# A change to a kernel

A Trainium2 kernel in raw Bass. Each change is traced through the code before it is run; then its result is given, and at the end why.

## The inputs

From the reference program:

~~~python
kernel_name = 'mk_gnn_ffn_d2_gnn_r32_b489b9'
~~~

The reference program's inputs, by name, type and shape:

~~~text
x: float32 [3125, 256]
src: int32 [50000]
dst: int32 [50000]
L0_gnn_W_lin: float32 [256, 256]
L0_gnn_b_lin: float32 [256]
L0_gnn_W_gat: float32 [256, 256]
L0_gnn_attn_l: float32 [8, 32]
L0_gnn_attn_r: float32 [8, 32]
L0_gnn_gat_bias: float32 [256]
L0_ffn_W_fx: float32 [256, 512]
L0_ffn_b_fx: float32 [512]
L0_ffn_W_x: float32 [256, 512]
L0_ffn_b_x: float32 [512]
L0_ffn_W_slice: float32 [64, 64]
L0_ffn_b_slice: float32 [64]
L0_ffn_W_q: float32 [64, 64]
L0_ffn_W_k: float32 [64, 64]
L0_ffn_W_v: float32 [64, 64]
L0_ffn_W_out: float32 [512, 256]
L0_ffn_b_out: float32 [256]
L0_ffn_temperature: float32 [1, 8, 1, 1]
L1_gnn_W1: float32 [256, 512]
L1_gnn_b1: float32 [256]
L1_gnn_W2: float32 [256, 256]
L1_gnn_b2: float32 [256]
L1_gnn_w_ih: float32 [768, 256]
L1_gnn_w_hh: float32 [768, 256]
L1_gnn_b_ih: float32 [768]
L1_gnn_b_hh: float32 [768]
L1_gnn_gamma: float32 [256]
L1_gnn_beta: float32 [256]
L1_ffn_Wg: float32 [256, 8]
L1_ffn_bg: float32 [8]
L1_ffn_bias: float32 [8]
L1_ffn_W1: float32 [8, 256, 512]
L1_ffn_b1: float32 [8, 512]
L1_ffn_W2: float32 [8, 512, 256]
L1_ffn_b2: float32 [8, 256]
~~~

## The kernel

This version passes the check below. Parts that the changes do not touch are left out, as marked.

~~~python
from contextlib import ExitStack
import concourse.bass as bass
from concourse import mybir
from concourse.alu_op_type import AluOpType as ALU
ACT = mybir.ActivationFunctionType
F32 = mybir.dt.float32
I32 = mybir.dt.int32
AX = mybir.AxisListType.X
DVE, SP = mybir.EngineType.DVE, mybir.EngineType.SP
PE, ACTE = mybir.EngineType.PE, mybir.EngineType.Activation
P = 128
N = 3125
NT = -(-N // P)
NP = NT * P
TAIL = N - (NT - 1) * P
D = 256
# ... lines 17 to 26 left out
SH, SD = 8, 64
SI = SH * SD
PAIRS = SH // 2
NE, ED = 8, 512
EK = ED // P
U = 5
GROUPS = NT // U
BIG = 1.0e30
EPS = 1e-5
RW = 2 + 2 * H1
# ... lines 37 to 56 left out
    def sb(name, shape, dtype=F32):
        return ctx.enter_context(nc.sbuf_tensor(tag + name, shape, dtype))
    def sem(name):
        handle = nc.alloc_semaphore(name=tag + name)
        k.semaphores.append(handle)
        return handle
# ... lines 63 to 99 left out
def load_weights(k, sp, sem, pairs):
    for dst, src in pairs:
        sp.dma_start(dst, src).then_inc(sem, 16)
    return 16 * len(pairs)
# ... lines 104 to 107 left out
        self.placed, self.scattering, self.sent = sem("send_placed"), sem("scattering"), [sem("sent0"), sem("sent1")]
# ... lines 109 to 139 left out
def staggered(engine, stages):
    deepest = max(lag for _, lag in stages)
    first = deepest + 4 + (NT - deepest) % 4
# ... lines 143 to 153 left out
def row(v):
    return v.rearrange("(a d) -> a d", a=1)
def across(v):
    return row(v).to_broadcast([P, v.shape[0]])
def chunks(w):
    return w.rearrange("(c p) n -> p c n", p=P)
def setup(k):
    nc, t = k.nc, k.t
    ctx, sb, sem = phase(k)
    with ctx:
# ... lines 164 to 171 left out
        with nc.Block() as block:
# ... lines 173 to 188 left out
            def _(pool):
# ... lines 190 to 206 left out
                nc.gpsimd.affine_select(out=k.ident[:], in_=k.ident[:], compare_op=ALU.not_equal, fill=1.0,
                                        base=0, pattern=[[-1, P]], channel_multiplier=1).then_inc(made2, 1)
                nc.gpsimd.affine_select(out=k.tri_incl[:], in_=k.tri_incl[:], compare_op=ALU.is_ge, fill=0.0,
                                        base=0, pattern=[[1, P]], channel_multiplier=-1).then_inc(made2, 1)
                nc.gpsimd.affine_select(out=k.tri_strict[:], in_=k.tri_strict[:], compare_op=ALU.is_ge, fill=0.0,
                                        base=-1, pattern=[[1, P]], channel_multiplier=-1).then_inc(made2, 1)
                nc.gpsimd.affine_select(out=k.mask[:, NT - 1:NT], in_=k.mask[:, NT - 1:NT], compare_op=ALU.is_ge,
                                        fill=0.0, base=TAIL - 1, pattern=[[0, 1]],
                                        channel_multiplier=-1).then_inc(made2, 1)
# ... lines 216 to 236 left out
def sort_pass(k, shift, buckets):
    nc, t = k.nc, k.t
    ctx, sb, sem = phase(k)
    with ctx:
        bkt_i, bkt = sb("bucket_i", [P, EC], I32), sb("bucket", [P, EC])
        scan, part, pos = sb("scan", [P, EC]), sb("part", [P, EC]), sb("pos", [P, EC])
        counts, total, before = sb("counts", [P, P]), sb("total", [P, P]), sb("before", [P, P])
        sender = Sender(k, sb, sem)
        dve_step, source_set, counted, summed, placed, tallied, scanned, scattered, reloaded = (
# ... lines 246 to 309 left out
def edge_tables(k, sb, sem):
# ... lines 311 to 324 left out
        sem(s) for s in ("counted", "summed", "tiles_ready", "cum_ready", "grid_ready", "table_ready"))
    def number(pool):
# ... lines 327 to 329 left out
        step = Steps(dve, dve_step)
# ... lines 331 to 333 left out
        for n, (key, base, start, tile) in enumerate(((k.dst_i, k.base_dst, k.start_dst, k.tile_dst),
                                                      (k.src_i, k.base_src, k.start_src, k.tile_src))):
# ... lines 336 to 395 left out
def gat_tables(k):
    nc, t = k.nc, k.t
    ctx, sb, sem = phase(k)
    C = 2 * D + 2 * H1
    with ctx:
# ... lines 401 to 418 left out
        with nc.Block() as block:
# ... lines 420 to 442 left out
            def _(dve):
# ... lines 444 to 463 left out
                def leave(i, o):
                    bank, xsl = 2 + 2 * (o % 2), k.xs[:, bass.ts(i, D)]
# ... lines 466 to 538 left out
def gat_scores(k):
    nc, t = k.nc, k.t
    ctx, sb, sem = phase(k)
    W = 14
    with ctx:
        number, count, total = edge_tables(k, sb, sem)
# ... lines 545 to 554 left out
        landed = [sem("landed0"), sem("landed1")]
# ... lines 556 to 558 left out
        with nc.Block() as block:
# ... lines 560 to 586 left out
            def _(dve):
# ... lines 588 to 610 left out
                tail, head, first, final = (turned[:, n, :] for n in range(4))
                linked, reach, back, run, cin, cout = (line[:, n, :] for n in range(6))
# ... lines 613 to 648 left out
SLOTS = BATCH * BSETS
# ... lines 650 to 656 left out
def gat_edges(k):
    nc, t = k.nc, k.t
    ctx, sb, sem = phase(k)
    W = D + H1
    with ctx:
        acc = sb("acc", [P, NT * W])
        rec, rows = sb("rec", [P, SLOTS, RW], I32), sb("rows", [P, SLOTS, D])
# ... lines 664 to 673 left out
        placed, hot_made, hot_turned, hot_copied, expanded, scored, shifted, raised, weighted, exp_done, multiplied, added = (
            sem(s) for s in ("placed", "hot_made", "hot_turned", "hot_copied", "expanded", "scored", "shifted", "raised",
                             "weighted", "exp_done", "multiplied", "added"))
        with nc.Block() as block:
# ... lines 678 to 703 left out
            def _(dve):
# ... lines 705 to 797 left out
                base = step.n
                for i in range(NT):
                    a, xsl, y = acc3[:, i, 0:D], k.xs[:, bass.ts(i, D)], top[:, i % 2, :]
# ... lines 801 to 887 left out
def slice_attention(k):
    nc, t = k.nc, k.t
    ctx, sb, sem = phase(k)
    PD = 2 * SD
    with ctx:
# ... lines 893 to 908 left out
        token, norm = sb("token", [PD, PAIRS, PD]), sb("norm", [PD, PAIRS])
# ... lines 910 to 913 left out
        S = {n: sem(n) for n in (
            "loaded", "zeroed", "dve_step", "act_step", "stats_ready", "sqrt_ready", "fused", "copied", "bias_out",
            "bias_in", "w_ready", "normed", "turned", "turned_copied", "product", "scored", "raised", "weighed",
            "tokens", "soft_turned", "soft_kept", "fixed", "mid_pe", "mid_dve", "mid_act", "cut", "result",
            "added", "peaked", "summed")}
        HALVES = ((0, SD), (SD, PD))
        with nc.Block() as block:
# ... lines 921 to 943 left out
            def _(dve):
# ... lines 945 to 950 left out
                nc.vector.tensor_tensor(sl_row[:], k.ps[0:SH, 2, 0:SD], b_slice[:], ALU.add).then_inc(S["copied"], 1)
# ... lines 952 to 958 left out
                nc.vector.memset(token[:], 0.0).then_inc(S["fixed"], 1)
# ... lines 960 to 965 left out
                def norm_row(i, o):
                    if not isinstance(i, int) or i >= 4:
                        dve.wait_ge(S["turned"], i - 3)
                    nc.vector.tensor_scalar(xn[:, o, :], k.xs[:, bass.ts(i, D)], mv[:, 0, bass.ds(i, 1)],
                                            mv[:, 4, bass.ds(i, 1)], ALU.subtract, ALU.mult).then_inc(S["normed"], 1)
                def raise_scores(i, o):
# ... lines 972 to 982 left out
                    nc.vector.tensor_tensor(s3, s3, peak[:, o, :].unsqueeze(2).to_broadcast([P, SH, SD]),
                                            ALU.subtract).then_inc(S["raised"], 1)
                def divide(i, o):
                    s3 = soft[:, o, :].rearrange("p (h g) -> p h g", g=SD)
                    dve.wait_ge(S["weighed"], i + 1)
# ... lines 988 to 1037 left out
                with dve.Fori(0, GROUPS) as g:
                    for u in range(U):
                        i = g * U + u
                        dve.wait_ge(S["result"], i + 1)
                        xsl = k.xs[:, bass.ts(i, D)]
                        nc.vector.tensor_tensor(xsl, xsl, k.ps[:, u % 2, 0:D], ALU.add).then_inc(S["cut"], 1)
                        dve.wait_ge(S["cut"], NT + i + 1)
                        nc.vector.tensor_tensor(xsl, xsl, b_out[:], ALU.add).then_inc(S["added"], 1)
            @block.scalar
            def _(act):
                emit_sqrt(k, act, mv, S["stats_ready"], S["sqrt_ready"])
                def copy_turned(i, o):
# ... lines 1050 to 1052 left out
                    nc.scalar.copy(xt[:, o, :], k.ps[:, 0, 0:D]).then_inc(S["turned_copied"], 1)
                def exponents(i, o):
                    act.wait_ge(S["raised"], i + 1)
                    nc.scalar.activation(soft[:, o, :], soft[:, o, :], ACT.Exp).then_inc(S["weighed"], 1)
# ... lines 1057 to 1066 left out
                with act.Fori(0, GROUPS) as g:
                    for u in range(U):
                        i = g * U + u
                        act.wait_ge(S["result"], g * U)
# ... lines 1071 to 1073 left out
            def _(pe):
# ... lines 1075 to 1080 left out
                nc.tensor.matmul(k.ps[0:SH, 2, 0:SD], b_x[:], w_slice[:], start=True, stop=True).then_inc(S["fused"], 1)
# ... lines 1082 to 1146 left out
                with pe.Fori(0, GROUPS) as g:
                    for u in range(U):
                        i = g * U + u
                        pe.wait_ge(S["act_step"], i + 1)
                        pe.wait_ge(S["added"], i - 1 if u >= 2 else g * U)
# ... lines 1152 to 1155 left out
def message_tables(k):
    nc, t = k.nc, k.t
    ctx, sb, sem = phase(k)
    with ctx:
        w, b1 = sb("w", [P, KC, 2 * D]), sb("b1", [P, D])
# ... lines 1161 to 1167 left out
        with nc.Block() as block:
# ... lines 1169 to 1182 left out
            def _(dve):
# ... lines 1184 to 1186 left out
                def norm_row(i, o):
                    if not isinstance(i, int) or i >= 4:
                        dve.wait_ge(turned, i - 3)
                    nc.vector.tensor_scalar(xn[:, o, :], k.xs[:, bass.ts(i, D)], mv[:, 0, bass.ds(i, 1)],
                                            mv[:, 4, bass.ds(i, 1)], ALU.subtract, ALU.mult).then_inc(normed, 1)
# ... lines 1192 to 1199 left out
            def _(act):
                emit_sqrt(k, act, mv, stats_ready, sqrt_ready)
                def keep_turned(i, o):
# ... lines 1203 to 1205 left out
                    nc.scalar.copy(xt[:, o, :], k.ps[:, o % 2, 0:D]).then_inc(turned_copied, 1)
# ... lines 1207 to 1226 left out
def message_edges(k):
    nc, t = k.nc, k.t
    ctx, sb, sem = phase(k)
    W = D + 1
    with ctx:
        acc = k.sums
        rec, rows = sb("rec", [P, SLOTS, 2], I32), sb("rows", [P, SLOTS, D])
# ... lines 1234 to 1239 left out
        placed, hot_made, hot_turned, hot_copied, expanded, raised, silu_done, multiplied, added, prepared = (
            sem(s) for s in ("placed", "hot_made", "hot_turned", "hot_copied", "expanded", "raised", "silu_done", "multiplied",
                             "added", "prepared"))
        with nc.Block() as block:
            @block.sync
            def _(sp):
                with sp.Fori(0, BODIES) as g:
                    for part in range(SLOTS // 8):
                        _, start = nc.values_load_multi_w_load_instructions(
                            k.start_src[0:1, bass.ds(g * SLOTS + part * 8, 8)], engines=(SP,), min_val=0, max_val=EP)
                        for n in range(8):
                            s = part * 8 + n
                            sp.wait_ge(raised, g * BSETS + s // BATCH + 1)
                            sp.dma_start(rec[:, s, :], t["rec_src"][bass.ds(start[n], P), :]).then_inc(rec_landed[s], 16)
            @block.gpsimd
            def _(pool):
                with pool.Fori(0, BODIES) as g:
                    for s in range(SLOTS):
                        pool.wait_ge(rec_landed[s], 16 * (g + 1))
                        pool.sem_inc(started, 1)
                        nc.gpsimd.indirect_dma_start(
                            rows[:, s, :], None, t["msg_rows"][:, :],
                            bass.IndirectOffsetOnAxis(ap=rec[:, s, 0:1], axis=0)).then_inc(row_landed[s], 16)
            @block.vector
            def _(dve):
                dve.sem_inc(raised, BSETS)
# ... lines 1266 to 1268 left out
                def find_places(g, c):
# ... lines 1270 to 1272 left out
                    nc.vector.tensor_tensor(places[:, c % 2, :], rec[:, s0:s0 + BATCH, 1].bitcast(F32),
                                            k.base_src[:, bass.ds(B * BATCH, BATCH)], ALU.subtract).then_inc(placed, 1)
# ... lines 1275 to 1282 left out
                def add_rows(g, c):
# ... lines 1284 to 1294 left out
                    last.then_inc(raised, 1)
# ... lines 1296 to 1332 left out
            def _(act):
# ... lines 1334 to 1340 left out
                def body(g, first, last):
                    if first:
                        copy_turned(0, 0)
                    for c in range(BSETS):
# ... lines 1345 to 1348 left out
                        act.wait_ge(raised, g * BSETS + c + 1 + BSETS)
# ... lines 1350 to 1353 left out
            def _(pe):
# ... lines 1355 to 1363 left out
                def expand(g, c, tile):
                    B = g * BSETS + c
                    pe.wait_ge(hot_copied, B + 1)
                    pe.wait_ge(raised, B + BSETS)
# ... lines 1368 to 1398 left out
def gated_update(k):
    nc, t = k.nc, k.t
    ctx, sb, sem = phase(k)
    W, G = D + 1, 3 * D
    FR = mybir.dt.float32r
    with ctx:
        w_hh, w_ih = sb("w_hh", [P, KC, G]), sb("w_ih", [P, KC, G])
        w2, b2 = sb("w2", [P, KC, D]), sb("b2", [P, KC])
# ... lines 1407 to 1411 left out
        inv, full = sb("inv", [P, NT]), sb("full", [P, NT])
# ... lines 1413 to 1422 left out
        S = {n: sem(n) for n in names}
        sums3 = k.sums[:].rearrange("p (i c) -> p i c", c=W)
        outv = k.new_rows
        with nc.Block() as block:
# ... lines 1427 to 1435 left out
            def _(pool):
# ... lines 1437 to 1441 left out
                nc.gpsimd.tensor_tensor(w_hh_l[:], w_hh[:], w_hh_h[:].bitcast(F32), ALU.subtract).then_inc(S["w_split"], 1)
                def add_beta(i, o):
                    pool.wait_ge(S["normed"], i + 1)
                    pool.sem_inc(S["adding"], 1)
                    xsl = k.xs[:, bass.ts(i, D)]
                    nc.gpsimd.tensor_tensor(xsl, xsl, beta[:], ALU.add)
                staggered(pool, [(add_beta, 0)])
                with pool.Fori(0, GROUPS) as g:
                    pool.wait_ge(S["layer_normed"], g + 1)
                    pool.sem_inc(S["adding"], 1)
# ... lines 1452 to 1456 left out
            def _(dve):
# ... lines 1458 to 1466 left out
                for n in range(2 * KC):
                    cols = slice(0, 2 * D) if n % 2 == 0 else slice(2 * D, G)
                    dve.wait_ge(S["w_high"], n + 1)
                    nc.vector.tensor_tensor(w_in_l[:, n // 2, cols], k.ps[:, n, 0:cols.stop - cols.start],
                                            w_in_h[:, n // 2, cols].bitcast(F32), ALU.subtract).then_inc(S["w_ready"], 1)
                dve.wait_ge(S["w_high"], 2 * KC + 1)
                nc.vector.tensor_tensor(bias_l[:], bias[:], bias_h[:].bitcast(F32), ALU.subtract).then_inc(S["w_ready"], 1)
# ... lines 1474 to 1483 left out
                def low_part(i, slot):
                    o = slot % 2
                    dve.wait_ge(S["turned_copied"], i + 1)
                    nc.vector.tensor_tensor(both_l[:, o, :, :], k.ps[:, o, :].rearrange("p (a b) -> p a b", b=P),
                                            both_h[:, o, :, :].bitcast(F32), ALU.subtract).then_inc(S["halved"], 1)
                def update(i, slot):
# ... lines 1490 to 1504 left out
                    nc.vector.tensor_scalar(outv[:, bass.ts(i, D)], new[:, o, :], 1.0, None,
                                            ALU.mult).then_inc(S["finished"], 1)
                staggered(dve, [(prepare, 0), (low_part, 1), (update, 2)])
                dve.wait_ge(S["finished"], NT)
# ... lines 1509 to 1516 left out
                with dve.Fori(0, GROUPS) as g:
                    dve.wait_ge(S["times_gamma"], g + 1)
                    for u in range(U):
                        xsl = k.xs[:, bass.ts(g * U + u, D)]
                        last = nc.vector.tensor_tensor(xsl, xsl, outv[:, bass.ts(g * U + u, D)], ALU.add)
                    last.then_inc(S["residual_added"], 1)
                dve.wait_ge(S["residual_added"], GROUPS)
            @block.scalar
            def _(act):
                emit_sqrt(k, act, mv, S["stats_ready"], S["sqrt_ready"])
                act.wait_ge(S["fused"], 1)
                for n in range(2 * KC):
                    cols = slice(0, 2 * D) if n % 2 == 0 else slice(2 * D, G)
                    nc.scalar.copy(w_in_h[:, n // 2, cols], k.ps[:, n, 0:cols.stop - cols.start]).then_inc(S["w_high"], 1)
                act.wait_ge(S["bias_whole"], 2)
                nc.scalar.copy(bias_h[:], bias[:]).then_inc(S["w_high"], 1)
                def copy_turned(i, slot):
# ... lines 1534 to 1538 left out
                    nc.scalar.copy(ones_t[:, o, :], k.ps[0:3, 6, 0:P]).then_inc(S["turned_copied"], 1)
                def gates(i, slot):
                    o = slot % 2
                    act.wait_ge(S["product"], i + 1)
                    if not isinstance(i, int) or i >= 2:
                        act.wait_ge(S["finished"], i - 1)
# ... lines 1545 to 1550 left out
            def _(pe):
# ... lines 1552 to 1577 left out
                def products(i, slot):
# ... lines 1579 to 1583 left out
                    def product(out, parts, cols, bias_cols):
                        first = True
                        for at, w_h, w_l in parts:
                            for c in range(KC):
                                x_h, x_l = both_h[:, o, at + c, :], both_l[:, o, at + c, :]
                                for x, w in ((x_h, w_h), (x_h, w_l), (x_l, w_h)):
                                    nc.tensor.matmul(out, x, w[:, c, cols], start=first, stop=False)
                                    first = False
# ... lines 1592 to 1598 left out
GS = 2 * P
EG = 2 * N // GS + NE
EG = EG + (-EG) % 4
SLOT_TILES = 2 * EG
assert EG % 4 == 0 and 2 * SLOT_TILES <= 512 and SLOT_TILES <= P
def grouped(engine, one):
    for n in range(4):
        one(n, n, 0)
    with engine.Fori(1, EG // 4 - 1) as q:
        for n in range(4):
            one(q * 4 + n, n, q)
    for n in range(EG - 4, EG):
        one(n, n % 4, EG // 4 - 1)
def experts(k):
    nc, t = k.nc, k.t
# ... lines 1614 to 1627 stand in the diff
        best = sb("best", [P, 6, NT])
        ends = sb("ends", [P, 6, NE])
        ends_i = sb("ends_i", [P, NE], I32)
        who = sb("who", [1, EG + 4], I32)
        spot_i, part_i = sb("spot_i", [P, 2 * NT], I32), sb("part_i", [P, 2, 2 * NT], I32)
        spot_f = sb("spot_f", [P, 2, 2 * NT])
        value = sb("value", [P, 2, 2 * NT])
# ... lines 1635 to 1641 stand in the diff
        y = sb("y", [P, 2, 2, D])
        spare = rows[:].rearrange("p s u d -> p (s u d)")
        HOTS, HIGHS = 2 * B5 * P, B5 * SLOT_TILES
        low_hot = spare[:, 0:HOTS].rearrange("p (b n c) -> p b n c", b=2, n=B5)
        high_hot = spare[:, HOTS:HOTS + HIGHS].rearrange("p (n c) -> p n c", n=B5)
# ... lines 1647 to 1662 stand in the diff
        with nc.Block() as block:
# ... lines 1664 to 1740 stand in the diff
                emit_norm(k, dve, st, mv, S["stats_ready"], S["sqrt_ready"], step)
                step(nc.vector.tensor_scalar(rank[:], k.iota[:, 0:NE], -1.0, float(NE), ALU.mult, ALU.add))
                def norm_row(i, o):
                    if not isinstance(i, int) or i >= 4:
                        dve.wait_ge(S["turned"], i - 3)
                        dve.wait_ge(stored[o], (i - o) * 4)
# ... lines 1747 to 1754 stand in the diff
                def same(v):
                    return v[:].unsqueeze(1).to_broadcast([P, NT, NE])
                step(nc.vector.tensor_tensor(logit[:], k.ps[:, 7, 0:NT * NE].rearrange("p (i e) -> p i e", e=NE),
                                             same(b_gate), ALU.add))
                step(nc.vector.tensor_tensor(logit[:], logit[:], same(g_bias), ALU.add))
                for hot, top in ((one, best[:, 0, :]), (two, best[:, 1, :])):
                    step(nc.vector.tensor_reduce(top, logit[:], AX, ALU.max))
                    step(nc.vector.tensor_tensor(eq[:], logit[:], spread(top), ALU.is_equal))
                    step(nc.vector.tensor_tensor(eq[:], eq[:], same(rank), ALU.mult))
# ... lines 1764 to 1768 left out
                nc.vector.tensor_tensor(best[:, 3, :], best[:, 1, :], best[:, 0, :], ALU.subtract).then_inc(S["gap"], 1)
                step(nc.vector.tensor_tensor(eq[:], one[:], two[:], ALU.add))
                nc.vector.tensor_tensor(eq[:], eq[:], spread(k.mask[:]), ALU.mult).then_inc(S["chosen"], 1)
                dve.wait_ge(S["gap_exp"], 1)
                step(nc.vector.tensor_scalar(best[:, 4, :], best[:, 3, :], 1.0, None, ALU.add))
                step(nc.vector.reciprocal(best[:, 4, :], best[:, 4, :]))
# ... lines 1775 to 1781 stand in the diff
                count, upto, groups, group_end, shift = (ends[:, n, :] for n in range(5))
                step(nc.vector.tensor_copy(cum, total))
                step(nc.vector.tensor_reduce(count, cum, AX, ALU.add))
                step(nc.vector.tensor_tensor_scan(cum.rearrange("p e i -> p (e i)"), k.ones_e[:, 0:NT * NE],
                                                  cum.rearrange("p e i -> p (e i)"), 0.0, ALU.mult, ALU.add))
                step(nc.vector.tensor_copy(upto, cum[:, :, NT - 1]))
                step(nc.vector.tensor_tensor(cum, cum, total, ALU.subtract))
                step(nc.vector.tensor_scalar(groups, count, float(GS - 1), None, ALU.add))
# ... lines 1790 to 1802 left out
                nc.vector.tensor_copy(who[:, 0:EG], slot_f[0:1, 0, 0:EG]).then_inc(S["experts_known"], 1)
# ... lines 1804 to 1814 left out
                for b in range(2 * NT // B5):
                    cols = slice(b * B5, (b + 1) * B5)
# ... lines 1817 to 1820 left out
                    step(nc.vector.tensor_tensor(high_hot, iota_h[:].unsqueeze(1).to_broadcast([P, B5, SLOT_TILES]),
                                                 spot_f[:, 1, cols].unsqueeze(2).to_broadcast([P, B5, SLOT_TILES]),
                                                 ALU.is_equal))
                    for v in range(2):
                        last = nc.vector.tensor_tensor(
                            moving[b % 2][:, :, v, :], high_hot,
                            value[:, v, cols].unsqueeze(2).to_broadcast([P, B5, SLOT_TILES]), ALU.mult)
                    last.then_inc(S["list_made"], 1)
                    dve.wait_ge(S["list_made"], b + 1)
                dve.wait_ge(S["listed"], 1)
# ... lines 1831 to 1844 stand in the diff
                                            x_h[:, s % 2].bitcast(F32), ALU.subtract).then_inc(S["x_low"], 1)
                def low_weights(g, s):
                    e = expert_of(DVE, g)
                    dve.wait_ge(S["w1_high"], g + 1)
                    nc.vector.tensor_tensor(
                        now_l[:, s % 2].rearrange("p c n -> p (c n)"),
                        w1[:].rearrange("p e c n -> p (e c n)")[:, bass.ds(e * (KC * ED), KC * ED)],
                        now_h[:, s % 2].rearrange("p c n -> p (c n)").bitcast(F32), ALU.subtract).then_inc(S["w1_low"], 1)
                def low_hidden(g, s):
# ... lines 1854 to 1865 stand in the diff
                        dve.wait_ge(S["based"], 2 * g + (u + 1))
                        nc.vector.tensor_scalar(y[:, s % 2, u, :], y[:, s % 2, u, :], slot_w[:, bass.ds(g * 2 + u, 1)],
                                                None, ALU.mult).then_inc(S["weighed"], 1)
                def one_group(g, s, q):
                    if not isinstance(g, int) or g < EG - 1:
                        low_rows(g + 1, s + 1)
# ... lines 1872 to 1882 stand in the diff
                def keep_turned(i, o):
                    act.wait_ge(S["turned"], i + 1)
                    if not isinstance(i, int) or i >= 4:
# ... lines 1886 to 1897 stand in the diff
                        act.wait_ge(S["hidden"], EK * (g - 1))
                    nc.scalar.copy(x_h[:, s % 2], k.ps[:, s % 2, :].rearrange("p (c n) -> p c n", n=GS)).then_inc(
                        S["x_high"], 1)
                def high_weights(g, s):
                    e = expert_of(ACTE, g)
                    if not isinstance(g, int) or g >= 2:
                        act.wait_ge(S["hidden"], EK * (g - 1))
                    nc.scalar.copy(now_h[:, s % 2].rearrange("p c n -> p (c n)"),
                                   w1[:].rearrange("p e c n -> p (e c n)")[:, bass.ds(e * (KC * ED), KC * ED)]).then_inc(
                                       S["w1_high"], 1)
                def raise_hidden(g, s):
                    e = expert_of(ACTE, g)
                    for m in range(EK):
                        act.wait_ge(S["hidden"], EK * g + (m + 1))
                        if m == 0 and (not isinstance(g, int) or g >= 1):
                            act.wait_ge(S["hidden_low"], g)
                        nc.scalar.activation(active[:, m, :], k.ps[:, 2 + m, 0:GS], ACT.Relu,
                                             bias=b1[:, bass.ds(e * EK + m, 1)]).then_inc(S["raised"], 1)
                    if not isinstance(g, int) or g >= 2:
                        act.wait_ge(S["projected"], 2 * (g - 1))
                    act.wait_ge(S["raised"], EK * (g + 1))
                    nc.scalar.copy(hid_h[:, s % 2], active[:]).then_inc(S["hidden_high"], 1)
                def one_group(g, s, q):
                    if not isinstance(g, int) or g < EG - 1:
                        high_rows(g + 1, s + 1)
                        high_weights(g + 1, s + 1)
                    raise_hidden(g, s)
                high_weights(0, 0)
                high_rows(0, 0)
# ... lines 1927 to 1933 stand in the diff
                        pe.wait_ge(S["turned_copied"], i - 1)
                    for c in range(KC):
                        last = nc.tensor.transpose(k.ps[:, o % 2, bass.ts(c, P)], xn[:, o, bass.ts(c, P)], k.ident[:])
                    last.then_inc(S["turned"], 1)
                def gate(i, o):
                    pe.wait_ge(S["turned_copied"], i + 1)
                    for c in range(KC):
                        last = nc.tensor.matmul(k.ps[:, 7, bass.ts(i, NE)], xt[:, o, c, :], w_gate[:, c, :],
# ... lines 1942 to 1945 left out
                flat = eq[:].rearrange("p i e -> p (i e)")
                nc.tensor.matmul(k.ps[:, 4, 0:NT * NE], k.tri_strict[:], flat, start=True, stop=True)
                nc.tensor.matmul(k.ps[:, 5, 0:NT * NE], k.ones[:], flat, start=True, stop=True).then_inc(S["ranked"], 1)
                lists = 2 * NT // B5
                for b in range(lists):
                    pe.wait_ge(S["list_made"], b + 1)
                    for n in range(B5):
                        last = nc.tensor.matmul(
                            k.ps[:, 6, 0:2 * SLOT_TILES], low_hot[:, b % 2, n, :],
                            moving[b % 2][:, n].rearrange("p v n -> p (v n)"),
                            start=b == 0 and n == 0, stop=b == lists - 1 and n == B5 - 1)
# ... lines 1957 to 1963 stand in the diff
                        pe.wait_ge(S["x_low"], g - 1)
                    for u in range(2):
                        for c in range(KC):
                            last = nc.tensor.transpose(k.ps[:, s % 2, c * GS + u * P:c * GS + (u + 1) * P],
                                                       rows[:, s % 4, u, bass.ts(c, P)], k.ident[:])
                    last.then_inc(S["rows_turned"], 1)
                def hidden(g, s):
                    pe.wait_ge(S["x_low"], g + 1)
                    pe.wait_ge(S["w1_low"], g + 1)
                    for m in range(EK):
                        if not isinstance(g, int) or g >= 1:
                            pe.wait_ge(S["raised"], EK * (g - 1) + (m + 1))
                        for c in range(KC):
                            w_h, w_l = (w[:, s % 2, c, bass.ts(m, P)] for w in (now_h, now_l))
                            for w, x in ((w_h, x_h), (w_h, x_l), (w_l, x_h)):
                                last = nc.tensor.matmul(k.ps[:, 2 + m, 0:GS], w, x[:, s % 2, c, :],
                                                        start=c == 0 and x is x_h and w is w_h,
                                                        stop=c == KC - 1 and w is w_l)
# ... lines 1982 to 1987 stand in the diff
                            pe.wait_ge(S["based"], 2 * (g - 1) + (u + 1))
                        for m in range(EK):
                            a_h, a_l = (x[:, s % 2, m, bass.ts(u, P)] for x in (hid_h, hid_l))
                            w_h, w_l = (w[:].rearrange("p e m d -> p (e m d)")[:, bass.ds(e * (EK * D) + m * D, D)]
                                        for w in (w2_h, w2_l))
# ... lines 1993 to 1995 left out
                        last.then_inc(S["projected"], 1)
# ... lines 1997 to 2008 left out
        def sb(name, shape, dtype=F32):
            return ctx.enter_context(nc.sbuf_tensor(name, shape, dtype))
        k = Kept(nc, t)
        k.ps = ctx.enter_context(nc.psum_tensor("banks", [P, 8, 512], F32))
        k.xs = sb("xs", [P, NT * D])
        k.ident, k.ones = sb("ident", [P, P]), sb("ones", [P, P])
        k.tri_incl, k.tri_strict = sb("tri_incl", [P, P]), sb("tri_strict", [P, P])
        k.iota, k.mask = sb("iota", [P, P]), sb("mask", [P, NT])
# ... lines 2017 to 2022 left out
    def sb(name, shape, dtype=F32):
        return edges.enter_context(nc.sbuf_tensor(name, shape, dtype))
# ... lines 2025 to 2047 left out
_LAYOUT = {
# ... lines 2049 to 2066 left out
    "w_gate": ("L1_ffn_Wg", lambda a: a), "b_gate": ("L1_ffn_bg", lambda a: a),
    "gate_bias": ("L1_ffn_bias", lambda a: a),
    "e_w1": ("L1_ffn_W1", lambda a: a), "e_b1_cols": ("L1_ffn_b1", lambda a: a.reshape(NE * EK, P).T),
    "e_w2": ("L1_ffn_W2", lambda a: a), "e_b2": ("L1_ffn_b2", lambda a: a),
}
# ... lines 2072 to 2078 stand in the diff
    import concourse.bacc as bacc
    from concourse.bass_utils import run_bass_kernel_spmd as run
    nc = bacc.Bacc("TRN2", target_bir_lowering=False, num_devices=1)
# ... lines 2082 to 2091 left out
~~~

## The check

Each version is built for the chip and then run in the instruction-level simulator with its race detector on. The run must end, and the outputs must be finite and agree with the reference within bounds. A version can fail by a data race, a semaphore race, a deadlock, NaN or inf, wrong values, a read of memory that it has not written, or a refusal by the build. The simulator fills memory that was never written with NaN and refuses most reads of bytes that still belong to an earlier tile.

## Change 1, to the kernel above

~~~diff
--- before.py
+++ after.py
@@ -1614,14 +1614,15 @@
     ctx, sb, sem = phase(k)
     FR = mybir.dt.float32r
     B5 = 5
+    TOK = U * P
     with ctx:
         w1 = sb("w1", [P, NE, KC, ED])
         w2_h, w2_l = sb("w2_h", [P, NE, EK, D], FR), sb("w2_l", [P, NE, EK, D], FR)
         now_h, now_l = sb("now_h", [P, 2, KC, ED], FR), sb("now_l", [P, 2, KC, ED], FR)
         b1, b2 = sb("b1", [P, NE * EK]), sb("b2", [P, NE * D])
         w_gate, b_gate, g_bias = sb("w_gate", [P, KC, NE]), sb("b_gate", [P, NE]), sb("g_bias", [P, NE])
-        rank, cap, iota_h = sb("rank", [P, NE]), sb("cap", [P, 2]), sb("iota_h", [P, SLOT_TILES])
-        number = sb("number", [P, NT])
+        rank, cap, iota_h = sb("rank", [P, NE]), sb("cap", [P, SLOT_TILES]), sb("iota_h", [P, SLOT_TILES])
+        number = sb("number", [P, 2 * NT])
         st, mv = sb("st", [P, NT * 6]), sb("mv", [P, 5, NT])
         xn, xt = sb("xn", [P, 4, D]), sb("xt", [P, 4, KC, P])
         logit, eq, one, two, spot = (sb(n, [P, NT, NE]) for n in ("logit", "eq", "one", "two", "spot"))
@@ -1635,7 +1636,6 @@
         slot_f, slot_w = sb("slot_f", [P, 3, SLOT_TILES]), sb("slot_w", [P, SLOT_TILES])
         take, give = sb("take", [P, SLOT_TILES], I32), sb("give", [P, SLOT_TILES], I32)
         rows = sb("rows", [P, 4, 2, D])
-        take_now, give_now = sb("take_now", [P, 4, 2], I32), sb("give_now", [P, 2, 2], I32)
         x_h, x_l = sb("x_h", [P, 2, KC, GS], FR), sb("x_l", [P, 2, KC, GS], FR)
         active = sb("active", [P, EK, GS])
         hid_h, hid_l = sb("hid_h", [P, 2, EK, GS], FR), sb("hid_l", [P, 2, EK, GS], FR)
@@ -1647,16 +1647,21 @@
         who_f = spare[:, 0:EG * NE].rearrange("p (g e) -> p g e", e=NE)
         moving = [a.rearrange("p a b -> p (a b)")[:, 0:2 * HIGHS].rearrange("p (n v c) -> p n v c", n=B5, v=2)
                   for a in (active[:], xt[:].rearrange("p o c n -> p o (c n)"))]
+        PART_SIZE = 2 * U * D
+        last_part = [a[:, n * PART_SIZE:(n + 1) * PART_SIZE].rearrange("p (c i d) -> p c i d", c=2, i=U) for a, n in (
+            [(w1[:].rearrange("p e c n -> p (e c n)"), n) for n in range(3)] +
+            [(w2_h[:].bitcast(F32).rearrange("p e c n -> p (e c n)"), n) for n in range(2)])]
         cum = logit[:].rearrange("p i e -> p (i e)").rearrange("p (e i) -> p e i", e=NE)
         names = ("gate_loaded", "w1_loaded", "filled", "dve_step", "stats_ready", "sqrt_ready", "normed", "turned",
                  "turned_copied", "gated", "gap", "gap_exp", "chosen", "ranked", "listed", "list_made", "list_used",
                  "lists_ready", "experts_known", "w2_high", "w2_low", "rows_turned", "x_high", "x_low", "w1_high", "w1_low",
-                 "hidden", "raised", "hidden_high", "hidden_low", "projected", "based", "weighed", "scattering", "scattered",
-                 "seeded", "copied_out", "gathering", "started")
+                 "hidden", "raised", "hidden_high", "hidden_low", "projected", "based", "weighed", "copied_out", "finished", "started", "seeded")
         S = {n: sem(n) for n in names}
         w2_loaded = [sem(f"w2_loaded{e}") for e in range(NE)]
         stored = [sem(f"stored{o}") for o in range(4)]
         landed = [sem(f"landed{s}") for s in range(4)]
+        scattered = [sem(f"scattered{s}") for s in range(2)]
+        back = [sem(f"back{g}") for g in range(GROUPS)]
         def expert_of(engine, g):
             return nc.values_load_multi_w_load_instructions(
                 who[0:1, bass.ds(g, 1)], engines=(engine,), min_val=0, max_val=NE - 1)[1][0]
@@ -1664,77 +1669,72 @@
             @block.sync
             def _(sp):
                 load_weights(k, sp, S["gate_loaded"], [
-                    (w_gate[:], chunks(t["w_gate"])), (b_gate[:], across(t["b_gate"])), (g_bias[:], across(t["gate_bias"])),
-                    (b1[:], t["e_b1_cols"]), (b2[:], row(t["e_b2"].rearrange("e d -> (e d)")).to_broadcast([P, NE * D]))])
-                sp.dma_start(t["acc_rows"][0:NP, :].rearrange("(i p) d -> p i d", p=P),
-                             k.xs[:].rearrange("p (i d) -> p i d", d=D)).then_inc(S["seeded"], 16)
-                sp.wait_ge(S["filled"], 1)
-                sp.dma_start(t["acc_rows"][NP:NP + GS, :].rearrange("(u p) d -> p u d", p=P), y[:, 0, :, :]).then_inc(
-                    S["seeded"], 16)
+                    (w_gate[:], chunks(t["w_gate"])), (b_gate[:], across(t["b_gate"])), (g_bias[:], across(t["gate_bias"]))])
                 for e in range(NE):
                     sp.dma_start(w2_l[:, e].bitcast(F32), chunks(t["e_w2"][e])).then_inc(w2_loaded[e], 16)
+                sp.wait_ge(S["filled"], 1)
+                for c in range(2):
+                    sp.dma_start(t["expert_rows"][c * NP + N:(c + 1) * NP, :], y[0:NP - N, 0, 0, :]).then_inc(S["seeded"], 16)
                 def store(i, o):
                     sp.wait_ge(S["normed"], i + 1)
                     sp.dma_start(t["xn_rows"][bass.ts(i, P), :], xn[:, o, :]).then_inc(stored[o], 16)
                 staggered(sp, [(store, 0)])
+                load_weights(k, sp, S["w1_loaded"], [
+                    (b1[:], t["e_b1_cols"]), (b2[:], row(t["e_b2"].rearrange("e d -> (e d)")).to_broadcast([P, NE * D]))])
                 for e in range(NE):
                     sp.dma_start(w1[:, e], chunks(t["e_w1"][e])).then_inc(S["w1_loaded"], 16)
-                sp.wait_ge(S["scattered"], 32 * EG)
-                flat = "n d -> (n d)"
-                sp.dma_start(t["out"].rearrange(flat).rearrange("(p c) -> p c", p=P),
-                             t["acc_rows"][0:N, :].rearrange(flat).rearrange("(p c) -> p c", p=P)).then_inc(
-                                 S["copied_out"], 16)
-                sp.wait_ge(S["copied_out"], 16)
+                for s in range(2):
+                    sp.wait_ge(scattered[s], 16 * EG)
+                for g in range(GROUPS):
+                    a = g * TOK
+                    for c in range(2):
+                        sp.dma_start(last_part[g][:, c], t["expert_rows"][c * NP + a:c * NP + a + TOK, :].rearrange(
+                            "(i p) d -> p i d", p=P)).then_inc(back[g], 16)
+                for g in range(GROUPS):
+                    sp.wait_ge(S["finished"], 2 * g + 2)
+                    full = U if g < GROUPS - 1 else U - 1
+                    a = g * U
+                    sp.dma_start(t["out"][a * P:(a + full) * P, :].rearrange("(i p) d -> p i d", p=P),
+                                 k.xs[:, a * D:(a + full) * D].rearrange("p (i d) -> p i d", d=D)).then_inc(
+                                     S["copied_out"], 16)
+                sp.dma_start(t["out"][(NT - 1) * P:N, :], k.xs[0:TAIL, (NT - 1) * D:]).then_inc(S["copied_out"], 16)
+                sp.wait_ge(S["copied_out"], 16 * (GROUPS + 1))
             @block.gpsimd
             def _(pool):
-                nc.gpsimd.memset(y[:, 0, :, :], 0.0).then_inc(S["filled"], 1)
-                nc.gpsimd.iota(number[:], pattern=[[P, NT]], base=1, channel_multiplier=1,
+                nc.gpsimd.memset(y[:, 0, 0, :], 0.0).then_inc(S["filled"], 1)
+                nc.gpsimd.iota(number[:], pattern=[[NP, 2], [P, NT]], base=1, channel_multiplier=1,
                                allow_small_or_imprecise_dtypes=True).then_inc(S["filled"], 1)
-                nc.gpsimd.iota(cap[:], pattern=[[P, 2]], base=NP + 1, channel_multiplier=1,
+                nc.gpsimd.iota(cap[:], pattern=[[P, SLOT_TILES]], base=2 * NP + 1, channel_multiplier=1,
                                allow_small_or_imprecise_dtypes=True).then_inc(S["filled"], 1)
                 nc.gpsimd.iota(iota_h[:], pattern=[[1, SLOT_TILES]], base=0, channel_multiplier=0,
                                allow_small_or_imprecise_dtypes=True).then_inc(S["filled"], 1)
-                for e in range(NE):
-                    pool.wait_ge(w2_loaded[e], 16)
-                    nc.gpsimd.tensor_copy(w2_h[:, e], w2_l[:, e].bitcast(F32)).then_inc(S["w2_high"], 1)
-                    pool.wait_ge(S["w2_high"], e + 1)
-                    nc.gpsimd.tensor_tensor(w2_l[:, e], w2_l[:, e].bitcast(F32), w2_h[:, e].bitcast(F32),
-                                            ALU.subtract).then_inc(S["w2_low"], 1)
                 pool.wait_ge(S["lists_ready"], 1)
                 for o in range(4):
                     pool.wait_ge(stored[o], 16 * len(range(o, NT, 4)))
-                pool.wait_ge(S["seeded"], 32)
-                def gather(g, s):
-                    if not isinstance(g, int) or g >= 4:
+                def gather(g):
+                    if g >= 4:
                         pool.wait_ge(S["rows_turned"], g - 3)
-                    nc.gpsimd.tensor_copy(take_now[:, s, :], take[:, bass.ds(g * 2, 2)]).then_inc(S["gathering"], 1)
-                    pool.wait_ge(S["gathering"], g + 1)
                     pool.sem_inc(S["started"], 1)
                     for u in range(2):
                         nc.gpsimd.indirect_dma_start(
-                            rows[:, s, u, :], None, t["xn_rows"][:, :],
-                            bass.IndirectOffsetOnAxis(ap=take_now[:, s, u:u + 1], axis=0)).then_inc(landed[s], 16)
-                def scatter(g, s):
-                    pool.wait_ge(S["weighed"], 2 * g + 2)
-                    if not isinstance(g, int) or g >= 1:
-                        pool.wait_ge(S["scattered"], 32 * g)
-                    nc.gpsimd.tensor_copy(give_now[:, s % 2, :], give[:, bass.ds(g * 2, 2)]).then_inc(S["scattering"], 1)
-                    pool.wait_ge(S["scattering"], g + 1)
-                    pool.sem_inc(S["started"], 1)
+                            rows[:, g % 4, u, :], None, t["xn_rows"][:, :],
+                            bass.IndirectOffsetOnAxis(ap=take[:, 2 * g + u:2 * g + u + 1], axis=0)).then_inc(landed[g % 4], 16)
+                def scatter(g):
                     for u in range(2):
+                        pool.wait_ge(S["weighed"], 2 * g + u + 1)
+                        pool.sem_inc(S["started"], 1)
                         nc.gpsimd.indirect_dma_start(
-                            t["acc_rows"][:, :], bass.IndirectOffsetOnAxis(ap=give_now[:, s % 2, u:u + 1], axis=0),
-                            y[:, s % 2, u, :], None, compute_op=ALU.add).then_inc(S["scattered"], 16)
-                def step(g, s, q):
-                    if not isinstance(g, int) or g < EG - 3:
-                        gather(g + 3, (s + 3) % 4)
-                    if not isinstance(g, int) or g >= 2:
-                        scatter(g - 2, (s + 2) % 4)
+                            t["expert_rows"][:, :], bass.IndirectOffsetOnAxis(ap=give[:, 2 * g + u:2 * g + u + 1], axis=0),
+                            y[:, g % 2, u, :], None).then_inc(scattered[g % 2], 16)
                 for g in range(3):
-                    gather(g, g)
-                grouped(pool, step)
+                    gather(g)
+                for g in range(EG):
+                    if g < EG - 3:
+                        gather(g + 3)
+                    if g >= 2:
+                        scatter(g - 2)
                 for g in range(EG - 2, EG):
-                    scatter(g, g % 4)
+                    scatter(g)
             @block.vector
             def _(dve):
                 step = Steps(dve, S["dve_step"])
@@ -1747,8 +1747,15 @@
                     nc.vector.tensor_scalar(xn[:, o, :], k.xs[:, bass.ts(i, D)], mv[:, 0, bass.ds(i, 1)],
                                             mv[:, 4, bass.ds(i, 1)], ALU.subtract, ALU.mult).then_inc(S["normed"], 1)
                 staggered(dve, [(norm_row, 0)])
-                dve.wait_ge(S["gate_loaded"], 80)
+                def low_second(first, last):
+                    for e in range(first, last):
+                        dve.wait_ge(S["w2_high"], e + 1)
+                        nc.vector.tensor_tensor(w2_l[:, e], w2_l[:, e].bitcast(F32), w2_h[:, e].bitcast(F32),
+                                                ALU.subtract).then_inc(S["w2_low"], 1)
+                low_second(0, NE // 2)
+                dve.wait_ge(S["gate_loaded"], 48)
                 dve.wait_ge(S["filled"], 4)
+                dve.wait_ge(S["seeded"], 32)
                 dve.wait_ge(S["gated"], NT)
                 def spread(v):
                     return v.unsqueeze(2).to_broadcast([P, NT, NE])
@@ -1775,7 +1782,7 @@
                 step(nc.vector.tensor_tensor(best[:, 5, :], best[:, 3, :], best[:, 4, :], ALU.mult))
                 for c in range(2):
                     cols = slice(c * NT, (c + 1) * NT)
-                    step(nc.vector.tensor_tensor(value[:, 0, cols], number[:], k.mask[:], ALU.mult))
+                    step(nc.vector.tensor_tensor(value[:, 0, cols], number[:, cols], k.mask[:], ALU.mult))
                     step(nc.vector.tensor_tensor(value[:, 1, cols], best[:, 4 + c, :], k.mask[:], ALU.mult))
                 dve.wait_ge(S["ranked"], 1)
                 total = k.ps[:, 5, 0:NT * NE].rearrange("p (i e) -> p e i", e=NE)
@@ -1831,14 +1838,15 @@
                 token, empty = slot_f[:, 1, :], slot_f[:, 2, :]
                 step(nc.vector.tensor_scalar(token, k.ps[:, 6, 0:SLOT_TILES], -1.0, None, ALU.add))
                 step(nc.vector.tensor_copy(slot_w[:], k.ps[:, 6, SLOT_TILES:2 * SLOT_TILES]))
-                step(nc.vector.tensor_scalar(take[:], token, 0.0, None, ALU.max))
                 step(nc.vector.tensor_scalar(empty, token, 0.0, None, ALU.is_lt))
-                step(nc.vector.tensor_tensor(empty.rearrange("p (g u) -> p g u", u=2),
-                                             empty.rearrange("p (g u) -> p g u", u=2),
-                                             cap[:].unsqueeze(1).to_broadcast([P, EG, 2]), ALU.mult))
-                nc.vector.tensor_tensor(give[:], token, empty, ALU.add).then_inc(S["lists_ready"], 1)
+                step(nc.vector.tensor_tensor(empty, empty, cap[:], ALU.mult))
+                step(nc.vector.tensor_tensor(give[:], token, empty, ALU.add))
+                step(nc.vector.tensor_scalar(empty, token, float(NP), float(-NP), ALU.is_ge, ALU.mult))
+                step(nc.vector.tensor_tensor(token, token, empty, ALU.add))
+                nc.vector.tensor_scalar(take[:], token, 0.0, None, ALU.max).then_inc(S["lists_ready"], 1)
                 dve.wait_ge(S["lists_ready"], 1)
-                dve.wait_ge(S["w1_loaded"], 16 * NE)
+                low_second(NE // 2, NE)
+                dve.wait_ge(S["w1_loaded"], 16 * (NE + 2))
                 def low_rows(g, s):
                     dve.wait_ge(S["x_high"], g + 1)
                     nc.vector.tensor_tensor(x_l[:, s % 2], k.ps[:, s % 2, :].rearrange("p (c n) -> p c n", n=GS),
@@ -1854,12 +1862,13 @@
                     dve.wait_ge(S["hidden_high"], g + 1)
                     nc.vector.tensor_tensor(hid_l[:, s % 2], active[:], hid_h[:, s % 2].bitcast(F32),
                                             ALU.subtract).then_inc(S["hidden_low"], 1)
-                def weigh(g, s):
+                def weigh(g, s, q):
                     e = expert_of(DVE, g)
+                    free = 64 * q + 32 * (s // 2)
                     for u in range(2):
                         dve.wait_ge(S["projected"], 2 * g + (u + 1))
                         if u == 0 and (not isinstance(g, int) or g >= 2):
-                            dve.wait_ge(S["scattered"], 32 * (g - 1))
+                            dve.wait_ge(scattered[s % 2], free)
                         nc.vector.tensor_tensor(y[:, s % 2, u, :], k.ps[:, 6 + u, 0:D], b2[:, bass.ds(e * D, D)],
                                                 ALU.add).then_inc(S["based"], 1)
                     for u in range(2):
@@ -1872,11 +1881,17 @@
                         low_weights(g + 1, s + 1)
                     low_hidden(g, s)
                     if not isinstance(g, int) or g >= 1:
-                        weigh(g - 1, s + 3)
+                        weigh(g - 1, (s + 3) % 4, q if s else q - 1)
                 low_rows(0, 0)
                 low_weights(0, 0)
                 grouped(dve, one_group)
-                weigh(EG - 1, (EG - 1) % 4)
+                weigh(EG - 1, 3, EG // 4 - 1)
+                for g in range(GROUPS):
+                    dve.wait_ge(back[g], 32)
+                    xsl = k.xs[:, g * U * D:(g + 1) * U * D].rearrange("p (i d) -> p i d", d=D)
+                    for c in range(2):
+                        nc.vector.tensor_tensor(xsl, xsl, last_part[g][:, c], ALU.add).then_inc(S["finished"], 1)
+                        dve.wait_ge(S["finished"], 2 * g + (c + 1))
             @block.scalar
             def _(act):
                 emit_sqrt(k, act, mv, S["stats_ready"], S["sqrt_ready"])
@@ -1886,12 +1901,14 @@
                         act.wait_ge(S["gated"], i - 3)
                     nc.scalar.copy(xt[:, o, :, :], k.ps[:, o % 2, 0:D].rearrange("p (c n) -> p c n", n=P)).then_inc(
                         S["turned_copied"], 1)
+                for e in range(NE):
+                    act.wait_ge(w2_loaded[e], 16)
+                    nc.scalar.copy(w2_h[:, e], w2_l[:, e].bitcast(F32)).then_inc(S["w2_high"], 1)
                 staggered(act, [(keep_turned, 0)])
                 act.wait_ge(S["gap"], 1)
                 nc.scalar.activation(best[:, 3, :], best[:, 3, :], ACT.Exp).then_inc(S["gap_exp"], 1)
-                act.wait_ge(S["gate_loaded"], 80)
                 act.wait_ge(S["experts_known"], 1)
-                act.wait_ge(S["w1_loaded"], 16 * NE)
+                act.wait_ge(S["w1_loaded"], 16 * (NE + 2))
                 def high_rows(g, s):
                     act.wait_ge(S["rows_turned"], g + 1)
                     if not isinstance(g, int) or g >= 2:
@@ -1927,7 +1944,7 @@
                 grouped(act, one_group)
             @block.tensor
             def _(pe):
-                pe.wait_ge(S["gate_loaded"], 80)
+                pe.wait_ge(S["gate_loaded"], 48)
                 def turn(i, o):
                     pe.wait_ge(S["normed"], i + 1)
                     if not isinstance(i, int) or i >= 2:
@@ -1957,7 +1974,6 @@
                     last.then_inc(S["list_used"] if b < lists - 1 else S["listed"], 1)
                 pe.wait_ge(S["experts_known"], 1)
                 pe.wait_ge(S["lists_ready"], 1)
-                pe.wait_ge(S["w2_low"], NE)
                 def turn_rows(g, s, ring):
                     pe.wait_ge(landed[s % 4], 32 * ring)
                     if not isinstance(g, int) or g >= 2:
@@ -1982,6 +1998,8 @@
                         last.then_inc(S["hidden"], 1)
                 def project(g, s):
                     e = expert_of(PE, g)
+                    if isinstance(g, int) and g == 0:
+                        pe.wait_ge(S["w2_low"], NE)
                     pe.wait_ge(S["hidden_low"], g + 1)
                     for u in range(2):
                         if not isinstance(g, int) or g >= 1:
@@ -2072,7 +2090,7 @@
 _TABLES = {
     "gat_rows": ((NP, D), F32), "el_rows": ((NP, H1), F32),
     "rec_gat": ((ER, RW), I32), "rec_src": ((ER, 2), I32), "rec_sort": ((EP, 2), I32), "msg_rows": ((NP, D), F32),
-    "slice_bias": ((SH, SD), F32), "xn_rows": ((NP, D), F32), "acc_rows": ((NP + 2 * P, D), F32),
+    "slice_bias": ((SH, SD), F32), "xn_rows": ((NP, D), F32), "expert_rows": ((2 * NP + SLOT_TILES * P, D), F32),
 }
 def kernel(**inputs):
     import numpy as np
~~~

### Trace

1. The hunks, in order.
 - Constants: `TOK = 640`. `cap` goes from [P,2] to [P,64] and `number` from [P,25] to [P,50].
 - `take_now` and `give_now` are removed.
 - `last_part` adds five views over `w1` and `w2_h`. Semaphores `scattering`, `gathering` and `S["scattered"]` go; `finished`, `scattered[2]` and `back[5]` come.
 - SP: the weight loads are split over two semaphores, the pad rows of `expert_rows` are seeded, rows are read back, and `out` is stored from `k.xs`.
 - Pool: smaller memset of `y`, new iotas, no w2 split, unrolled gathers and non-accumulating scatters.
 - DVE: `low_second`, new waits, new `give`/`take` arithmetic, `weigh` with `q`, final adds.
 - ACT: copies of `w2_h`, a dropped wait. PE: `gate_loaded` 48, and the `w2_low` wait moves into `project`.
 - `_TABLES`: `expert_rows` replaces `acc_rows`.

2. Sizes. NT=25, NP=3200, TAIL=53, EG = 6250//256 + 8 = 32, SLOT_TILES=64. PART_SIZE = 2·5·256 = 2560. `w1` holds 8·2·512 = 8192 floats per partition and three parts take 7680. `w2_h` holds 8·4·256 = 8192 and two parts take 5120. Both fit.

3. Space. Growth is 248 + 100 − 48 = 300 bytes per partition. The printed tensors of this phase come to 172032 (the large ones) + 10004 (the small ones), and the printed kept ones to 25600 + 2560 + 100, giving 210296. The Trainium skill's SBUF page gives about 208 KiB usable, so about 2,500 are left before `k.ones_e` and other kept tensors whose allocation lines are left out. `ones_e` needs at least 800 bytes. Nothing printed puts the total over, but it cannot be closed completely; a small risk stays.

4. Row numbers. `number` = c·3200 + 128i + p + 1, and `value[:, 0, cols]` now takes `number[:, cols]`, so choice 1 carries the +3200. Pattern counts 2·25 = 50 equal the tile's 50 elements. The largest value, 6325 for a real token, is exact in fp32. `token` = sum − 1 is 0..3124 for choice 0, 3200..6324 for choice 1, and −1 for an empty slot.

5. `give`. Empty: −1 + `cap` = −1 + 6401 + p + 128t, from 6400 to 6400 + 8191 = 14591. The table has 6400 + 8192 = 14592 rows. In bounds, and each empty slot has its own row, so no two scatters share one. Real slots go to c·3200 + token, which is unique too. Dropping `compute_op` therefore loses nothing.

6. `take`. `(token >= 3200) * -3200` added to `token` gives 0..3124, and −1 becomes 0 through max. `give` is computed before `token` changes. `lists_ready` is now on `take`; is `give` complete by then? It and the later operations go through `step`, whose body is left out but whose role in every earlier dependent chain is to order them; the DVE needs `empty` and `token` in between.

7. Seeding. `y[0:75,0,0,:]` is zeroed by the first Pool instruction, and SP waits `filled >= 1`. Both copies write 75 rows at 3125 and 6325. Could DVE overwrite `y` slot 0 while they read? `dve.wait_ge(S["seeded"], 32)` precedes `weigh(0)`. Two DMAs share the semaphore, but the wait is for the full sum. `filled` gets 1+1+1+1 = 4, matching DVE's wait.

8. Loads. `gate_loaded` = 3·16 = 48 for DVE and PE. `w1_loaded` = (2+8)·16 = 160 = 16·(NE+2), waited by ACT before `b1` and `w1`, and by DVE before `b2` and `w1`. ACT's dropped `gate_loaded` wait served `b1`, now covered by 160.

9. w2 split. ACT waits `w2_loaded[e]`, copies to `w2_h`, increments `w2_high`. DVE waits e+1, then overwrites `w2_l[:, e]` in place, after ACT has read it. Is there a cycle? ACT's copies need the SP loads, issued before SP's `filled` and `normed` waits, and stand behind `emit_sqrt`, whose `stats_ready` DVE raises before it waits for anything from ACT. `keep_turned` runs afterwards, and DVE's `norm_row` waits on `turned` are merely delayed. `low_second(4, 8)` comes before DVE's group work and needs `w2_high` 8, already produced before `staggered` on ACT. PE needs `w2_low` 8 only in `project` for integer g = 0. `grouped` calls the first four with Python integers; the PE calling lines are left out, but a call for group 0 comes from that part. `hidden` reads no w2.

10. Scatter counts. Group g adds 32 to `scattered[g % 2]`. `weigh(g)` must see every earlier same-parity group: 32·(2q + s//2), which is `free`. For g=2: q=0, s=2 gives 32, one group. At g=4, one_group calls `weigh(3, 3, 0)`: 32, group 1. At g=16: `weigh(15, 3, 3)` gives 224 = 7·32, groups 1..13. At g=28: `weigh(27, 3, 6)` gives 416 = 13·32. Last: `weigh(31, 3, 7)` gives 480 = 15·32. Each threshold is the whole sum issued so far on that semaphore, since scatter g waits `weighed` of g. Partial completions cannot meet it, the hazard the Trainium skill's DMA page describes for shared semaphores. SP's 512 = 16 groups · 32.

11. Pool order. Step g issues `gather(g+3)` after `rows_turned >= g`, then `scatter(g-2)`. DVE in one_group(g) needs rows g+1, gathered at Pool step g−2, whose predecessor `scatter(g-5)` needs `weigh(g-5)`, done in one_group(g−4). `weigh(g-1)` needs scatter g−3, issued at Pool step g−1 after `gather(g+2)`, which wants `rows_turned >= g-1`. No cycle. Slots: gather g reuses rows of g−4 after they are turned; `landed` grows by 32 per use as before. The last gather is 31 at g=28; scatters 30 and 31 follow the loop.

12. Indices. `take[:, 2g+u]` and `give[:, 2g+u]` are read directly and never rewritten, so removing the staging tiles and their semaphores opens no hazard. The gathers write `rows`, the former `low_hot` space, after `lists_ready`, which DVE reaches after `listed`. `y[:, g%2, u]` is scattered after `weighed >= 2g+u+1`, the exact increment for that half.

13. Several scatters are now in flight in one DRAM table. The DMA page orders nothing between them, but by step 5 their rows are disjoint, and the seed rows 3125..3199 and 6325..6399 are never targets. Seeding is also ordered before them through DVE and `lists_ready`.

14. Read back. Does the DMA into `w1` or `w2_h` meet a late reader? All scatters done implies `weighed` 64, hence `projected` 64, so the last PE reads of `w2_h` are done. `projected` in turn follows `hidden`, `w1_low` 32 and `w1_high` 32, the last reads of `w1` by DVE and ACT. Rows read: c·3200 + 640g .. +640, ending at 3200 and 6400. Each is written by a scatter or a seed, as every token holds one slot per choice.

15. Final sum. `back[g] >= 32` covers both DMAs. DVE adds c=0, waits `finished` 2g+1, adds c=1, waits 2g+2; the in-place dependency is fenced. Shapes are [P,5,256] throughout. SP waits 2g+2, stores full tiles (rows 2560..3071 for g=4), then 53 tail rows 3072..3124 after `finished` 10. `copied_out` = 6·16 = 96 = 16·(GROUPS+1). The residual is `k.xs` itself, formerly the seed of `acc_rows`, so the value is the same sum.

16. Operand legality. `w2_h` is written through a float32 bitcast by a non-casting SP DMA, as `w2_l` is. ACT's SBUF copy to float32r is a form also used for `now_h`. GpSimd touches no PSUM.

17. Weighing. No count, order or address fails. The riskiest new access is the read-back into `w1`/`w2_h` while experts might still read; `sp.wait_ge(scattered[s], 16 * EG)` closes it. Remaining doubt lies in the two-dimensional iota pattern on a flat tile and the space not printed. The forecast is a pass.

Verdict before the run: it passes the check (chance of passing: 87 in 100).

### Result

The version passed the check. It also gave the right result on a Trainium2 chip.

## Why change 1 passed

A near version produced NaN or inf:

~~~text
NonfiniteError: tab_expert_rows has 19200 nan elements, 11.71875%
~~~

From that version to this one:

~~~diff
--- before.py
+++ after.py
@@ -1656,5 +1656,5 @@
                  "turned_copied", "gated", "gap", "gap_exp", "chosen", "ranked", "listed", "list_made", "list_used",
                  "lists_ready", "experts_known", "w2_high", "w2_low", "rows_turned", "x_high", "x_low", "w1_high", "w1_low",
-                 "hidden", "raised", "hidden_high", "hidden_low", "projected", "based", "weighed", "copied_out", "finished", "started")
+                 "hidden", "raised", "hidden_high", "hidden_low", "projected", "based", "weighed", "copied_out", "finished", "started", "seeded")
         S = {n: sem(n) for n in names}
         w2_loaded = [sem(f"w2_loaded{e}") for e in range(NE)]
@@ -1673,4 +1673,7 @@
                 for e in range(NE):
                     sp.dma_start(w2_l[:, e].bitcast(F32), chunks(t["e_w2"][e])).then_inc(w2_loaded[e], 16)
+                sp.wait_ge(S["filled"], 1)
+                for c in range(2):
+                    sp.dma_start(t["expert_rows"][c * NP + N:(c + 1) * NP, :], y[0:NP - N, 0, 0, :]).then_inc(S["seeded"], 16)
                 def store(i, o):
                     sp.wait_ge(S["normed"], i + 1)
@@ -1699,4 +1702,5 @@
             @block.gpsimd
             def _(pool):
+                nc.gpsimd.memset(y[:, 0, 0, :], 0.0).then_inc(S["filled"], 1)
                 nc.gpsimd.iota(number[:], pattern=[[NP, 2], [P, NT]], base=1, channel_multiplier=1,
                                allow_small_or_imprecise_dtypes=True).then_inc(S["filled"], 1)
@@ -1751,5 +1755,6 @@
                 low_second(0, NE // 2)
                 dve.wait_ge(S["gate_loaded"], 48)
-                dve.wait_ge(S["filled"], 3)
+                dve.wait_ge(S["filled"], 4)
+                dve.wait_ge(S["seeded"], 32)
                 dve.wait_ge(S["gated"], NT)
                 def spread(v):
~~~

The new read-back fetches whole tiles: `last_part[g][:, c]` takes `c * NP + a` for `TOK` = 640 rows, so g = 4 reads rows 2560 to 3199 and 5760 to 6399 of `expert_rows`. The scatters reach only token rows 0 to 3124 and 3200 to 6324, and rows from 6400 up for empty slots. Rows 3125 to 3199 and 6325 to 6399 therefore need another writer.

The line that supplies it is the SP copy into `t["expert_rows"][c * NP + N:(c + 1) * NP, :]`, fed by the zeroed `y[:, 0, 0, :]`. `filled` orders the memset before it. `dve.wait_ge(S["seeded"], 32)` orders it before DVE reuses `y` and, through `lists_ready`, before the rest.

The near version lacks exactly these lines. Its message counts 19200 NaN elements: 75 rows of 256. At 11.71875 percent the whole is 163840 elements, which is 640 rows of 256, so the refused access is likely a single read-back DMA, the one for g = 4 and c = 0. The rule, that unwritten memory is NaN and such a read fails, comes from the check's statement and the message.

In the code those pad values would reach only partitions 53 to 127 of the last tile of `k.xs`, while `out` takes `k.xs[0:TAIL, ...]`. The near version on a chip: not run.

The trace in hindsight. Steps 7 and 14 decide it: step 7 gives the seeded rows and their two fences, and step 14 notes that every row read back is "written by a scatter or a seed". Step 17 ranks the reuse of `w1` and `w2_h` as riskiest, while the near version broke on the pad rows; both risks are closed in the trace. The recount of step 3 gives 210296 bytes and about 2,500 left, as written; the build settles that open space doubt, and the passing run the iota pattern doubt of step 17. Step 6 rested on the left-out body of `Steps`, and step 9 on the left-out PE calls.

To carry over. When a seeded accumulation table is replaced by plain scatters with a read-back in whole tiles, compare the row range read with the rows scattered, and find a writer for the pad rows even if their values never reach the output.
